# A change to a kernel

A Trainium2 kernel in raw Bass. Each change is traced through the code before it is run; then its result is given, and at the end why.

## The inputs

The reference program's inputs, by name, type and shape:

~~~text
x: float32 [4, 512, 256]
ctx_1024: float32 [4, 1601, 256]
L0_xattn_gamma_media: float32 [256]
L0_xattn_beta_media: float32 [256]
L0_xattn_gamma_lat: float32 [256]
L0_xattn_beta_lat: float32 [256]
L0_xattn_Wq: float32 [256, 1024]
L0_xattn_bq: float32 [1024]
L0_xattn_Wkv: float32 [256, 2048]
L0_xattn_bkv: float32 [2048]
L0_xattn_Wo: float32 [1024, 256]
L0_xattn_bo: float32 [256]
L0_ffn_w_router: float32 [256, 8]
L0_ffn_w1: float32 [8, 256, 1024]
L0_ffn_w2: float32 [8, 1024, 256]
L0_ffn_bias: float32 [1, 1, 256]
L1_xattn_Wq: float32 [256, 256]
L1_xattn_Wk: float32 [256, 256]
L1_xattn_Wv: float32 [256, 256]
L1_ffn_W1: float32 [8, 256, 1024]
L1_ffn_b1: float32 [8, 1024]
L1_ffn_W2: float32 [8, 1024, 256]
L1_ffn_b2: float32 [8, 256]
L1_ffn_Wr: float32 [256, 8]
L1_ffn_br: float32 [8]
~~~

## The kernel

This version passes the check below. Parts that the changes do not touch are left out, as marked.

~~~python
from contextlib import ExitStack
import concourse.bass as bass
from concourse import mybir
F32 = mybir.dt.float32
F16 = mybir.dt.float16
BF16 = mybir.dt.bfloat16
ALU = mybir.AluOpType
ACT = mybir.ActivationFunctionType
AX = mybir.AxisListType
P = 128
B, S, D = 4, 512, 256
M = 1601
KC = D // P
NT = B * S // P
ST = S // P
MT = -(-M // P)
MR = M - (MT - 1) * P
WS = 16.0
# ... lines 19 to 24 left out
def done(per, n, k):
    return (n + 1) * per + k + 1
def rows(j, tiles, last):
    return last if j == tiles - 1 else P
class Chain:
    def __init__(self, eng, sem, base=0, ):
        self.eng, self.sem, self.count, self.base = eng, sem, 0, base
# ... lines 32 to 38 left out
def ring(tiles, size):
    out = [j % size for j in range(tiles)]
    if tiles % size == 1:
        out[-1] = size - 2
    return out
def before(slots, j):
    same = [q for q in range(j) if slots[q] == slots[j]]
    return (0, same[-1]) if same else (-1, max(q for q in range(len(slots)) if slots[q] == slots[j]))
def attention0(nc, X, identf, io):
    KCH = chunks(J0)
    NA = 1 + len(KCH) + ST * len(KCH)
# ... lines 50 to 52 left out
    SCALE = DH0 ** -0.5 / (WS * WS)
    LAG = 2
    PR = ring(JT0, 5)
    SR = ring(JT0, 3)
    R, NS = max(PR) + 1, max(SR) + 1
    TAIL = [LAG + 1, LAG + 2, LAG + 4]
    with ExitStack() as ctx:
        def sb(name, shape, dt):
            return ctx.enter_context(nc.sbuf_tensor("a_" + name, shape, dt))
        def pb(name, shape, dt=F32):
            return ctx.enter_context(nc.psum_tensor("a_" + name, shape, dt))
        used = []
        def sem(name):
            used.append(ctx.enter_context(nc.semaphore("a_" + name)))
            return used[-1]
# ... lines 68 to 91 left out
        mc = sb("mc", [P, 2, ST], F32)
# ... lines 93 to 96 left out
        pf = sb("pf", [P, R, S], F32)
        ph, pl = sb("ph", [P, R, S], F16), sb("pl", [P, R, S], F16)
# ... lines 99 to 103 left out
        psA = [pb(f"psA{i}", [P, 512]) for i in range(2)]
        psS = [pb(f"psS{i}", [P, 512]) for i in range(NS)]
        psO = pb("psO", [P, 512])
        psW = pb("psW", [P, 2, D])
        psM = pb("psM", [P, 512])
        ring4 = psA + psS[0:2]
# ... lines 110 to 124 left out
        s_wH = sem("wH")
        s_wt = sem("wt")
        s_wL = sem("wL")
# ... lines 128 to 130 left out
        s_mc = sem("mc")
        s_mT = sem("mT")
        s_mrow = sem("mrow")
        s_sP = sem("sP")
        s_pF = sem("pF")
        s_pH = sem("pH")
        s_pL = sem("pL")
        s_pv = sem("pv")
# ... lines 139 to 146 left out
        def clear():
            with nc.Block(no_gpsimd_drain=True) as last:
                @last.gpsimd
                def _(g):
# ... lines 151 to 155 left out
        def _(sp):
# ... lines 157 to 172 left out
        def _(g):
# ... lines 174 to 224 left out
        SLOTS = pre_slots()
        NEXT = [[] for _ in range(JT0)]
# ... lines 227 to 231 left out
        NONE = [[] for _ in range(JT0)]
        @block.scalar
        def _(act):
# ... lines 235 to 261 left out
            def pre(n, h, p, what, b=None):
                if what[0] == "T":
                    turn(b, int(what[1:]))
                if what[0] != "A":
                    return
                a = int(what[1:])
                if a > len(KCH):
                    return
                act.wait_ge(s_aP, done(NA, n, a))
                act.nop(nofuse=True)
                if a == 0:
                    act.activation(qh[:, p, :], psA[0][:, :], ACT.Identity,
                                   bias=bq[:, bass.ds(h, 1)]).then_inc(s_aH, 1)
                else:
                    c0, cn = KCH[a - 1]
                    act.activation(kh[:, p, c0:c0 + cn], psA[a % 2][:, 0:cn], ACT.Identity,
                                   bias=bkv[:, bass.ds(h, 1)]).then_inc(s_aH, 1)
            def batch(b, last):
# ... lines 280 to 285 left out
                def main(h, p, slots, with_tail):
                    n = b * H0 + h
                    for j in range(JT0):
                        r = rows(j, JT0, JR0)
                        dn, pj = before(PR, j)
# ... lines 291 to 295 left out
                        act.activation(pf[0:r, PR[j], :], psS[SR[j]][0:r, :], ACT.Exp,
                                       scale=SCALE).then_inc(s_pF, 1)
                        act.wait_ge(s_pv, done(JT0, n + dn, pj))
                        act.activation(ph[0:r, PR[j], :], psS[SR[j]][0:r, :], ACT.Exp,
                                       scale=SCALE).then_inc(s_pH, 1)
# ... lines 301 to 314 left out
        def _(pe):
# ... lines 316 to 350 left out
            def value(b, i):
# ... lines 352 to 359 left out
                for k in range(KC):
                    cs = slice(j * P, j * P + r)
# ... lines 362 to 365 left out
            def pre(n, h, p, what, b=None):
                if what[0] == "T":
                    turn(b, int(what[1:]))
                    return
                if what == "mc":
                    return
                if what == "mT":
                    pe.wait_ge(s_mc, done(1, n, 0))
                    pe.wait_ge(s_rl, done(1, n, 0) - 2)
                    for it in range(ST):
                        ins = pe.transpose(psM[0:1, it * P:(it + 1) * P], mc[:, p, it:it + 1], identf[:, :])
                    ins.then_inc(s_mT, 1)
                    return
                a = int(what[1:])
                ps = psA[a % 2]
                pe.wait_ge(s_aF, done(NA, n, a - 2))
                if a == 0:
                    if isinstance(h, int) and h == 0:
                        pe.wait_ge(s_wL, done(NW, b, NG - 1))
                        pe.wait_ge(s_wl, 3)
                    for k in range(KC):
                        ws = bass.ds(h * DH0, DH0)
                        ins = triple(ps[:, 0:S], wqh[:, k, ws], wql[:, k, ws], xth[:, k, 0:S], xtl[:, k, 0:S],
                                     k == 0, k == KC - 1)
                elif a <= len(KCH):
                    c0, cn = KCH[a - 1]
                    for k in range(KC):
                        ws = bass.ds(h * DH0, DH0)
                        ins = triple(ps[:, 0:cn], wkvh[:, k, ws], wkvl[:, k, ws], xth[:, k, c0:c0 + cn],
                                     xtl[:, k, c0:c0 + cn], k == 0, k == KC - 1)
                else:
                    it, c = divmod(a - 1 - len(KCH), len(KCH))
                    c0, cn = KCH[c]
                    ins = pe.matmul(ps[:, 0:cn], qh[:, p, it * P:(it + 1) * P], kh[:, p, c0:c0 + cn],
                                    start=True, stop=True)
                ins.then_inc(s_aP, 1)
            def batch(b, last):
# ... lines 403 to 405 left out
                def pv(n, h, p, j):
                    r = rows(j, JT0, JR0)
                    vs = bass.ds(h * DH0, DH0)
                    pe.wait_ge(s_pH, done(JT0, n, j))
                    if j == 0:
                        pe.wait_ge(s_oL, done(1, n, 0) - 1)
                    pe.matmul(psO[:, :], vh[0:r, j, vs], ph[0:r, PR[j], :], start=(j == 0), stop=False)
                    pe.matmul(psO[:, :], vl[0:r, j, vs], ph[0:r, PR[j], :], start=False, stop=False)
                    pe.wait_ge(s_pL, done(JT0, n, j))
                    pe.matmul(psO[:, :], vh[0:r, j, vs], pl[0:r, PR[j], :], start=False,
                              stop=(j == JT0 - 1)).then_inc(s_pv, 1)
                def tail(n, h, p, step):
# ... lines 418 to 427 left out
                    for u in range(2):
                        it = 2 * (step - 1) + u
                        cs = slice(it * P, (it + 1) * P)
# ... lines 431 to 433 left out
                def main(h, p, slots, with_tail):
                    n = b * H0 + h
                    for j in range(JT0):
                        r = rows(j, JT0, JR0)
                        js = slice(j * P, j * P + r)
                        dn, pj = before(SR, j)
# ... lines 440 to 468 left out
        def _(v):
# ... lines 470 to 558 left out
            def value(b, i):
# ... lines 560 to 562 left out
                cs = slice(half * 512, half * 512 + 512)
                v.tensor_tensor(vl[0:r, j, cs], ring4[i % 4][0:r, :], vh[0:r, j, cs], ALU.subtract).then_inc(s_wL, 1)
            def pre(n, h, p, what, b=None):
                if what[0] == "T":
                    turn(b, int(what[1:]))
                    return
                if what == "mc":
                    v.wait_ge(s_aF, done(NA, n, NA - 1))
                    v.tensor_reduce(mc[:, p, :], mx[:, p, :, :], AX.X, ALU.max).then_inc(s_mc, 1)
                    return
                if what == "mT":
                    v.wait_ge(s_mT, done(1, n, 0))
                    v.tensor_scalar(mrow[:, p, :], psM[0:1, :], -1.0, None, ALU.mult).then_inc(s_mrow, 1)
                    return
                a = int(what[1:])
                ps = psA[a % 2]
                if a <= len(KCH):
                    v.wait_ge(s_aH, done(1 + len(KCH), n, a))
                    if a == 0:
                        v.scalar_tensor_tensor(ql[:, p, :], ps[:, :], bq[:, bass.ds(h, 1)], qh[:, p, :],
                                               ALU.add, ALU.subtract).then_inc(s_aF, 1)
                    else:
                        c0, cn = KCH[a - 1]
                        v.scalar_tensor_tensor(kl[:, p, c0:c0 + cn], ps[:, 0:cn], bkv[:, bass.ds(h, 1)],
                                               kh[:, p, c0:c0 + cn], ALU.add, ALU.subtract).then_inc(s_aF, 1)
                else:
                    it, c = divmod(a - 1 - len(KCH), len(KCH))
                    c0, cn = KCH[c]
                    v.wait_ge(s_aP, done(NA, n, a))
                    v.tensor_reduce(mx[:, p, it, c:c + 1], ps[:, 0:cn], AX.X, ALU.max).then_inc(s_aF, 1)
            def batch(b, last):
                one, two, three, four_ = ([], [], [], []) if last else norms(b + 1, NST)
                for i in range(NG, NW):
                    value(b, i)
                    q = i - NG
                    todo = one[q:q + 1]
                    if q >= NV // 3:
                        q -= NV // 3
                        per = NV - NV // 3
                        todo = todo + two[q * len(two) // per:(q + 1) * len(two) // per]
# ... lines 603 to 623 left out
                def main(h, p, slots, with_tail):
                    n = b * H0 + h
                    def low(j):
                        r = rows(j, JT0, JR0)
                        dn, pj = before(PR, j)
                        v.wait_ge(s_pH, done(JT0, n, j))
                        v.wait_ge(s_pv, done(JT0, n + dn, pj))
                        v.tensor_tensor(pl[0:r, PR[j], :], pf[0:r, PR[j], :], ph[0:r, PR[j], :],
                                        ALU.subtract).then_inc(s_pL, 1)
# ... lines 633 to 671 left out
def experts(nc, X, identf, io, layer):
    E, F = 8, 1024
    FT = F // P
# ... lines 675 to 680 left out
    MAXC = T // CH
# ... lines 682 to 686 left out
    PR = ring(FT, 4)
    HR = ring(FT, 3)
    GR = 4
    with ExitStack() as ctx:
        tag = f"f{layer}_"
        def sb(name, shape, dt=F32):
            return ctx.enter_context(nc.sbuf_tensor(tag + name, shape, dt))
        def sem(name):
            return ctx.enter_context(nc.semaphore(tag + name))
# ... lines 696 to 737 left out
        psH = [ctx.enter_context(nc.psum_tensor(tag + f"psH{i}", [P, 512], F32)) for i in range(3)]
        psX = ctx.enter_context(nc.psum_tensor(tag + "psX", [P, 512], F32))
        psY = [ctx.enter_context(nc.psum_tensor(tag + f"psY{i}", [P, 512], F32)) for i in range(2 * IT)]
        ring4 = psH + [psX]
# ... lines 742 to 787 left out
        block = ctx.enter_context(nc.Block(no_gpsimd_drain=True))
        NSMALL = 4 if layer else 2
        NCONST = 5 + 2 * E + MAXC + 5
        PIECES, EARLY = FT, 2
        PH = PIECES // 2
        PS = KC * F // PH
# ... lines 794 to 805 left out
        def pe_hidden(pe, L, n, p, e, f):
            dn, pf = before(HR, f)
            pe.wait_ge(L.hF, done(FT, n + dn, pf))
# ... lines 809 to 816 left out
        def pe_output(pe, L, n, p, e, f):
            ds = slice(f * D, (f + 1) * D)
# ... lines 819 to 821 left out
            pe.wait_ge(L.hH, done(FT, n, f))
# ... lines 823 to 826 left out
            pe.wait_ge(L.hL, done(FT, n, f))
# ... lines 828 to 846 left out
        def split_high(act, e, q):
            half, cs = q // PH, slice(q % PH * PS, (q % PH + 1) * PS)
# ... lines 849 to 851 left out
            act.activation(w, stage[:, half, cs], ACT.Copy, scale=WS).then_inc(s_wh, 1)
        def split_low(v, e, q):
            half, cs = q // PH, slice(q % PH * PS, (q % PH + 1) * PS)
            v.wait_ge(s_wh, e * PIECES + q + 1)
            w = [w16[:, bass.ds(e, 1), 2 * half + part, cs].rearrange("p a f -> p (a f)") for part in (0, 1)]
            v.scalar_tensor_tensor(w[1], stage[:, half, cs], WS, w[0], ALU.mult, ALU.subtract).then_inc(s_wl, 1)
        def act_turn(act, L, m, p):
            act.wait_ge(L.xP, m * 2 + p + 3)
            act.activation(xh[:, p, :, :].rearrange("p k t -> p (k t)"), psX[:, :], ACT.Copy).then_inc(L.xH, 1)
        def act_chunk(act, L, m, p, splits):
# ... lines 862 to 865 left out
            for f in range(FT):
                dn, pf = before(PR, f)
                bs = b1e[:, p, f:f + 1] if layer else 0.0
                ps = psH[HR[f]][:, 0:CH]
                act.wait_ge(L.hP, n * FT + f + 1)
                act.wait_ge(L.hU, done(FT, n + dn, pf))
                act.activation(hh[:, PR[f], :], ps, GELU, bias=bs, scale=1.0 / WS).then_inc(L.hH, 1)
                act.wait_ge(L.hL, done(FT, n + dn, pf))
                act.activation(hf[:, PR[f], :], ps, GELU, bias=bs, scale=1.0 / WS).then_inc(L.hF, 1)
# ... lines 875 to 878 left out
        def dve_turn(v, L, m, p):
            v.wait_ge(L.xH, m * 2 + p + 1)
            v.tensor_tensor(xl[:, p, :, :].rearrange("p k t -> p (k t)"), psX[:, :],
                            xh[:, p, :, :].rearrange("p k t -> p (k t)"), ALU.subtract).then_inc(L.xL, 1)
        def dve_bias(v, L, m, p, e, wait=True):
            if wait:
                v.wait_ge(L.hF, done(FT, m * 2 + p - 1, -1))
                v.nop(nofuse=True)
            v.tensor_copy(b1e[:, p, :], b1[:, bass.ds(e, 1), :].rearrange("p a f -> p (a f)")).then_inc(L.b1, 1)
        def dve_chunk(v, L, m, p, take, splits, bias_next):
            n = m * 2 + p
            for f in range(FT):
                dn, pf = before(PR, f)
                v.wait_ge(L.hF, done(FT, n, f))
                v.wait_ge(L.hU, done(FT, n + dn, pf))
                v.tensor_tensor(hl[:, PR[f], :], hf[:, PR[f], :], hh[:, PR[f], :], ALU.subtract).then_inc(L.hL, 1)
# ... lines 895 to 900 left out
            v.wait_ge(L.hU, done(FT, n, FT - 1))
            take(n)
        @block.sync
        def _(sp):
# ... lines 905 to 912 left out
            def load_weights(e, half):
                sp.wait_ge(s_wl, (e + 1) * PIECES - PIECES + (half + 1) * PH)
                if half == 0:
                    src = io[names[1]][bass.ds(e, 1)].rearrange("a (k p) f -> p (a k) f", p=P)
                    dst = stage[:, 0, :].rearrange("p (k f) -> p k f", k=KC)
                else:
                    src = io[names[2]][bass.ds(e, 1)].rearrange("a (f p) d -> p (a f) d", p=P)
                    dst = stage[:, 1, :].rearrange("p (f d) -> p f d", f=FT)
                sp.dma_start(dst, src).then_inc(s_w[half], 16)
# ... lines 922 to 965 left out
        def _(g):
# ... lines 967 to 991 left out
            g.wait_ge(s_const, NCONST)
# ... lines 993 to 1020 left out
        def _(act):
            act.sem_inc(main.hF, FT)
            act.sem_inc(main.hH, FT)
            act.wait_ge(s_small, 16 * NSMALL)
            act.activation(wrh[:, :, :], wr[:, :, :], ACT.Copy, scale=WS).then_inc(s_wr, 1)
            for i in range(GI):
                kk, q = i % KC, i // KC
                act.wait_ge(s_tP, i + 1)
                act.activation(xth[:, kk, q * 512:q * 512 + 512], ring4[i % 4][:, :], ACT.Copy).then_inc(s_tH, 1)
            act.wait_ge(s_sh, 1)
            act.activation(ex[:, :, :], sc2[:, :, :], ACT.Exp).then_inc(s_ex, 1)
# ... lines 1032 to 1051 left out
        def _(pe):
            pe.sem_inc(main.xP, 2)
            pe.sem_inc(main.hU, FT)
            pe.wait_ge(s_const, NCONST)
# ... lines 1056 to 1065 left out
            if layer:
                pe.transpose(psY[1][:, 0:E * FT], b1r[:, :], identf[0:E * FT, 0:E * FT]).then_inc(s_b1, 1)
# ... lines 1068 to 1121 left out
        def _(v):
            v.sem_inc(s_wl, PIECES)
            v.sem_inc(main.xL, 1)
            v.sem_inc(main.hL, FT)
# ... lines 1126 to 1136 left out
            v.wait_ge(s_const, NCONST)
            v.wait_ge(s_small, 16 * NSMALL)
            v.wait_ge(s_wr, 1)
            v.scalar_tensor_tensor(wrl[:, :, :], wr[:, :, :], WS, wrh[:, :, :], ALU.mult,
                                   ALU.subtract).then_inc(s_wr, 1)
# ... lines 1142 to 1148 left out
            for i in range(GI):
                kk, q = i % KC, i // KC
                cs = slice(q * 512, q * 512 + 512)
                v.wait_ge(s_tH, i + 1)
                v.tensor_tensor(xtl[:, kk, cs], ring4[i % 4][:, :], xth[:, kk, cs], ALU.subtract).then_inc(s_tL, 1)
# ... lines 1154 to 1176 left out
            v.tensor_tensor(sc2[:, :, :], lg[:, :, :], wide(m1), ALU.subtract).then_inc(s_sh, 1)
# ... lines 1178 to 1308 left out
def attention1(nc, X, identf, io):
    H, DH = 8, 32
    G = H * DH // P
    HG = H // G
    JT, JR = MT, MR
    KCH = chunks(M)
    NCK = len(KCH)
    NQ = KC * NT // 4 + G * B
    NGC = KC * -(-JT // 4)
    NV0 = NGC + G * NCK
    NW = NV0 + JT
    NA = 1 + ST * (NCK - 1)
# ... lines 1321 to 1332 stand in the diff
        def sem(name):
            return ctx.enter_context(nc.semaphore("c_" + name))
        wf = sb("wf", [P, 3, G, D])
        wth, wtl = sb("wth", [P, 3, KC, D], F16), sb("wtl", [P, 3, KC, D], F16)
        st, mv = sb("st", [P, NT, 6]), sb("mv", [P, NT, 2])
        ve, mhalf, rstd = sb("ve", [P, NT]), sb("mhalf", [P, NT]), sb("rstd", [P, NT])
        qhs, qls = sb("qhs", [P, G, B * S], F16), sb("qls", [P, G, B * S], F16)
        qst = sb("qst", [P, H, B * S], F16)
        ltn = qst[:, 0:H // 2, :].rearrange("p h n -> p (h n)").bitcast(F32).rearrange("p (t c) -> p t c", c=D)
        lth = qst[:, H // 2:H // 2 + KC, :]
        ltl = qst[:, H // 2 + KC:H, :]
        kst = sb("kst", [P, H, M], F16)
        khs, kls = sb("khs", [P, G, M], F16), sb("kls", [P, G, M], F16)
        vst = sb("vst", [P, JT, H, VC], F16)
# ... lines 1347 to 1362 stand in the diff
        s_st = sem("st")
        s_mv = sem("mv")
        s_pool = sem("pool")
        s_rstd = sem("rstd")
# ... lines 1367 to 1372 left out
        s_wH = sem("wH")
        s_wL = sem("wL")
        s_k = [sem(f"k{g}") for g in range(G)]
        s_aP = sem("aP")
        s_aF = sem("aF")
        s_mc = sem("mc")
# ... lines 1379 to 1385 stand in the diff
        s_pv = sem("pv")
        s_oF = sem("oF")
        s_tP = sem("tP")
# ... lines 1389 to 1410 stand in the diff
                sp.dma_start(wf[:, i, :, :], io[name].rearrange("(g p) c -> p g c", p=P)).then_inc(s_w, 16)
            def load_context(b):
                src = io["ctx_1024"][bass.ds(b, 1), :, :].rearrange("a m c -> (a m) c")
                sp.dma_start(cx[:, 0:MT - 1, :],
                             src[0:(MT - 1) * P, :].rearrange("(t p) c -> p t c", p=P)).then_inc(s_cx, 16)
                sp.dma_start(cx[0:MR, MT - 1, :], src[(MT - 1) * P:M, :]).then_inc(s_cx, 16)
            load_context(0)
            sp.wait_ge(s_uL, 3 + NQ)
            for h in range(H):
                r0 = (h % HG) * DH
# ... lines 1421 to 1427 stand in the diff
                        for piece, src in enumerate((khs, kls, khs)):
                            sp.dma_start(kst[piece * DH:(piece + 1) * DH, g * HG + u, :],
                                         src[u * DH:(u + 1) * DH, g, :]).then_inc(s_k[g], 16)
            with sp.Fori(0, B - 1) as b:
# ... lines 1432 to 1436 left out
        def _(g):
            g.memset(mhalf[:, :], -0.5).then_inc(s_const, 1)
            g.wait_ge(s_const, 1)
            g.wait_ge(s_mv, 1)
            g.tensor_scalar(ve[:, :], mv[:, :, 1], EPS, None, ALU.add).then_inc(s_pool, 1)
            g.wait_ge(s_pool, 1)
# ... lines 1443 to 1448 stand in the diff
            g.affine_select(out=fold[0:2 * DH, 0:DH], in_=fold[0:2 * DH, 0:DH], compare_op=ALU.not_equal, fill=1.0,
                            base=0, pattern=[[-1, DH]], channel_multiplier=1).then_inc(s_pool, 1)
            g.wait_ge(s_pool, 2)
            g.affine_select(out=fold[0:2 * DH, 0:DH], in_=fold[0:2 * DH, 0:DH], compare_op=ALU.not_equal, fill=1.0,
                            base=-DH, pattern=[[-1, DH]], channel_multiplier=1).then_inc(s_pool, 1)
            g.wait_ge(s_pool, 3)
# ... lines 1455 to 1472 stand in the diff
                ps = ring4[i % 4]
                if i < 3:
                    act.activation(wth[:, i, :, :].rearrange("p k n -> p (k n)"), ps[:, :], ACT.Copy,
                                   scale=WS).then_inc(s_uH, 1)
                elif i < 3 + KC * NT // 4:
                    k, q = (i - 3) % KC, (i - 3) // KC
                    act.activation(lth[:, k, q * 512:q * 512 + 512], ps[:, :], ACT.Copy).then_inc(s_uH, 1)
                else:
                    u = i - 3 - KC * NT // 4
                    g, b = u % G, u // G
                    act.activation(qhs[:, g, b * S:(b + 1) * S], ps[:, :], ACT.Copy, scale=1.0 / WS).then_inc(s_uH, 1)
            def event(b, i):
                act.wait_ge(s_wP, done(NW, b, i))
                if i < NGC:
                    k, q = i % KC, i // KC
                    n = min(512, M - q * 512)
                    act.activation(cth[:, k, q * 512:q * 512 + n], psA[i % 2][:, 0:n], ACT.Copy).then_inc(s_wH, 1)
                elif i < NV0:
                    g, c = divmod(i - NGC, NCK)
                    c0, cn = KCH[c]
                    act.activation(khs[:, g, c0:c0 + cn], psA[i % 2][:, 0:cn], ACT.Copy,
                                   scale=1.0 / WS).then_inc(s_wH, 1)
# ... lines 1495 to 1522 stand in the diff
                    main(h, True)
                main(H - 1, True, NONE if last else NEXT)
                out_copy(b * H + (H - 1))
            for i in range(NV0):
                event(0, i)
            with act.Fori(0, B - 1) as b:
                batch(b, False)
            batch(B - 1, True)
        @block.tensor
        def _(pe):
# ... lines 1533 to 1540 stand in the diff
                pe.matmul(out, hi, xl_, start=False, stop=False)
                return pe.matmul(out, lo, xh_, start=False, stop=last)
            pe.wait_ge(s_w, 48)
            for i in range(3 + NQ):
                ps = ring4[i % 4]
# ... lines 1546 to 1558 left out
                else:
# ... lines 1560 to 1563 left out
                    ts = slice(b * S, (b + 1) * S)
                    for k in range(KC):
                        ws = slice(g * P, (g + 1) * P)
# ... lines 1567 to 1569 left out
            pe.wait_ge(s_uL, 3 + NQ)
            pe.wait_ge(s_const, NCONST)
            def event(b, i):
                if i == 0:
                    pe.wait_ge(s_aF, (b * H) * NA + NA)
# ... lines 1575 to 1581 stand in the diff
                    pe.wait_ge(s_wL, done(NW, b, i - 2))
                elif i >= NV0 + 4:
                    pe.wait_ge(s_wL, done(NW, b, i - 4))
                if i < NGC:
                    k, q = i % KC, i // KC
                    for u in range(4):
# ... lines 1588 to 1590 left out
                        r = rows(tl, JT, JR)
                        ins = pe.transpose(psA[i % 2][:, u * P:u * P + r], cx[0:r, tl, k * P:(k + 1) * P],
                                           identf[0:r, 0:r])
                elif i < NV0:
                    g, c = divmod(i - NGC, NCK)
                    c0, cn = KCH[c]
                    for k in range(KC):
                        ws = slice(g * P, (g + 1) * P)
                        ins = triple(psA[i % 2][:, 0:cn], wth[:, 1, k, ws], wtl[:, 1, k, ws], cth[:, k, c0:c0 + cn],
                                     ctl[:, k, c0:c0 + cn], k == 0, k == KC - 1)
                else:
                    j = i - NV0
                    r = rows(j, JT, JR)
                    js = slice(j * P, j * P + r)
                    for k in range(KC):
                        ins = triple(ring4[i % 4][0:r, 0:D], cth[:, k, js], ctl[:, k, js], wth[:, 2, k, :],
                                     wtl[:, 2, k, :], k == 0, k == KC - 1)
                ins.then_inc(s_wP, 1)
            def batch(b, last):
# ... lines 1610 to 1616 stand in the diff
                    if what == "mT":
                        pe.wait_ge(s_mc, done(1, n, 0))
                        pe.wait_ge(s_tF, done(1, n, 0) - (0 if first else 1))
                        for it in range(ST):
                            ins = pe.transpose(psM[0:1, it * P:(it + 1) * P], mc[:, it:it + 1], identf[:, :])
                        ins.then_inc(s_mT, 1)
                        return
                    a = what
                    pe.wait_ge(s_aF, done(NA, n, a - 2 if a != 0 else -1))
                    if a == 0:
                        for it in range(ST):
                            c0, cn = KCH[-1]
                            ins = pe.matmul(psA[0][:, it * cn:(it + 1) * cn],
                                            head(qst, h, bass.ds(b * S + it * P, P), KR - 1),
                                            head(kst, h, slice(c0, c0 + cn), KR - 1), start=True, stop=True)
                        ins.then_inc(s_aP, 1)
                        return
                    it, c = divmod(a - 1, NCK - 1)
# ... lines 1635 to 1649 stand in the diff
                        pe.wait_ge(s_tF, done(1, n, 0))
                    else:
                        pe.wait_ge(s_mr, done(1, n, 0) + 1)
                    for it in range(ST):
                        ins = pe.matmul(psM[:, it * (DH + 1):(it + 1) * (DH + 1)], of[:, it * P:(it + 1) * P],
                                        fold[:, :], start=True, stop=True)
# ... lines 1656 to 1679 stand in the diff
                pe.wait_ge(s_q, 3 * H * 16)
                for what in sum(SLOTS, []):
# ... lines 1682 to 1692 stand in the diff
            with pe.Fori(0, B - 1) as b:
                batch(b, False)
            batch(B - 1, True)
        @block.vector
        def _(v):
            v.sem_inc(s_wL, NW)
            v.sem_inc(s_aF, NA)
            v.sem_inc(s_mc, 1)
            v.sem_inc(s_mr, 1)
            v.sem_inc(s_pL, len(VT))
# ... lines 1703 to 1716 left out
            for i in range(3 + NQ):
                ps = ring4[i % 4]
                v.wait_ge(s_uH, i + 1)
                if i < 3:
                    v.scalar_tensor_tensor(wtl[:, i, :, :].rearrange("p k n -> p (k n)"), ps[:, :], WS,
                                           wth[:, i, :, :].rearrange("p k n -> p (k n)"), ALU.mult,
                                           ALU.subtract).then_inc(s_uL, 1)
                elif i < 3 + KC * NT // 4:
                    k, q = (i - 3) % KC, (i - 3) // KC
                    cs = slice(q * 512, q * 512 + 512)
                    v.tensor_tensor(ltl[:, k, cs], ps[:, :], lth[:, k, cs], ALU.subtract).then_inc(s_uL, 1)
                else:
                    u = i - 3 - KC * NT // 4
                    g, b = u % G, u // G
                    cs = slice(b * S, (b + 1) * S)
                    v.scalar_tensor_tensor(qls[:, g, cs], ps[:, :], 1.0 / WS, qhs[:, g, cs], ALU.mult,
                                           ALU.subtract).then_inc(s_uL, 1)
            def event(b, i):
                v.wait_ge(s_wH, done(NW, b, i))
                if i < NGC:
                    k, q = i % KC, i // KC
                    n = min(512, M - q * 512)
                    cs = slice(q * 512, q * 512 + n)
                    v.tensor_tensor(ctl[:, k, cs], psA[i % 2][:, 0:n], cth[:, k, cs], ALU.subtract).then_inc(s_wL, 1)
                elif i < NV0:
                    g, c = divmod(i - NGC, NCK)
                    c0, cn = KCH[c]
                    v.scalar_tensor_tensor(kls[:, g, c0:c0 + cn], psA[i % 2][:, 0:cn], 1.0 / WS,
                                           khs[:, g, c0:c0 + cn], ALU.mult, ALU.subtract).then_inc(s_wL, 1)
# ... lines 1746 to 1751 stand in the diff
            def batch(b, last):
                for i in range(NV0, NW):
                    event(b, i)
                def pre(n, h, what):
                    if what == "mc":
                        v.wait_ge(s_aF, done(NA, n, NA - 1))
                        v.tensor_reduce(mc[:, :], mx[:, :, :], AX.X, ALU.max).then_inc(s_mc, 1)
                        return
                    if what == "mT":
                        v.wait_ge(s_mT, done(1, n, 0))
                        v.tensor_scalar(qst[KR - 1:KR, bass.ds(h, 1), bass.ds(b * S, S)].rearrange("p a n -> p (a n)"),
                                        psM[0:1, :], -1.0, None, ALU.mult).then_inc(s_mr, 1)
                        return
                    v.wait_ge(s_aP, done(NA, n, what))
                    if what == 0:
                        cn = KCH[-1][1]
                        v.tensor_reduce(mx[:, :, NCK - 1], psA[0][:, 0:ST * cn].rearrange("p (t n) -> p t n", n=cn), AX.X,
                                        ALU.max).then_inc(s_aF, 1)
                        return
                    it, c = divmod(what - 1, NCK - 1)
                    c0, cn = KCH[c]
                    v.tensor_reduce(mx[:, it, c:c + 1], psA[what % 2][:, 0:cn], AX.X, ALU.max).then_inc(s_aF, 1)
                def tail(n, h):
                    v.wait_ge(s_tP, done(1, n, 0))
                    pt = psM[:, 0:ST * (DH + 1)].rearrange("p (t n) -> p t n", n=DH + 1)
                    v.reciprocal(rl[:, :], pt[:, :, DH]).then_inc(s_rl, 1)
                    v.wait_ge(s_rl, done(1, n, 0))
                    for it in range(ST):
# ... lines 1780 to 1802 stand in the diff
                main(0, SLOTS, False)
# ... lines 1804 to 1809 stand in the diff
            with v.Fori(0, B - 1) as b:
                batch(b, False)
            batch(B - 1, True)
            v.wait_ge(s_tF, B * H + 2)
def build(nc, io, out, phases):
    with ExitStack() as ctx:
        X = ctx.enter_context(nc.sbuf_tensor("X", [P, NT, D], F32))
        identf = ctx.enter_context(nc.sbuf_tensor("identf", [P, P], F32))
        s_id = ctx.enter_context(nc.semaphore("s_id"))
        s_out = ctx.enter_context(nc.semaphore("s_out"))
        s_x = ctx.enter_context(nc.semaphore("s_x"))
        with nc.Block(no_gpsimd_drain=True) as block:
            @block.sync
            def _(sp):
# ... lines 1824 to 1826 left out
            def _(g):
# ... lines 1828 to 1840 left out
        with nc.Block(no_gpsimd_drain=True) as block:
            @block.sync
            def _(sp):
# ... lines 1844 to 1864 left out
~~~

## The check

Each version is built for the chip and then run in the instruction-level simulator with its race detector on. The run must end, and the outputs must be finite and agree with the reference within bounds. A version can fail by a data race, a semaphore race, a deadlock, NaN or inf, wrong values, a read of memory that it has not written, or a refusal by the build. The simulator fills memory that was never written with NaN and refuses most reads of bytes that still belong to an earlier tile. The race detector takes semaphore waits and drains, with what follows from them, as order. Queue order serves between TensorE's matmuls and transposes, except in the row-tile case below; on another engine it does not order a compute instruction's write after an earlier compute instruction's read, whatever the distance. It also counts as data races, when nothing orders them, two engines on one PSUM bank and 32-partition quadrant, reads included; two matmuls from different row tiles of one tiling mode into one bank and quadrant; and two Pool instructions in which different Q7 cores both read or both write the same 16 partitions, the cores being counted from each operand's start partition. A wait on an engine's compute instruction covers its earlier compute instructions. Most reads of SBUF or PSUM bytes last written under another tensor's name are refused, padding included.

## Change 1, to the kernel above

~~~diff
--- before.py
+++ after.py
@@ -1321,12 +1321,17 @@
     SCALE = DH ** -0.5
     KR = 3 * DH + 1
     VC = 2 * DH + 1
-    LAG = 5
-    PR = ring(JT, 7)
-    SR = ring(JT, 4)
-    R, NS = max(PR) + 1, max(SR) + 1
-    VT = [2, 6, 10]
-    GT = [j for j in range(JT) if j not in VT]
+    UT = [[2 * u, 2 * u + 1] for u in range(JT // 2)] + [[JT - 1]]
+    U = len(UT)
+    LAG = 3
+    PR = ring(U, 4)
+    SR = ring(U, 2)
+    R = max(PR) + 1
+    FU = [3]
+    FT = [j for u in FU for j in UT[u]]
+    VT = [U - 1]
+    GT = [u for u in range(U) if u not in VT + FU]
+    EX = [u for u in range(U) if u not in FU]
     with ExitStack() as ctx:
         def sb(name, shape, dt=F32):
             return ctx.enter_context(nc.sbuf_tensor("c_" + name, shape, dt))
@@ -1347,16 +1352,17 @@
         cx = sb("cx", [P, JT, D])
         cth, ctl = sb("cth", [P, KC, M], F16), sb("ctl", [P, KC, M], F16)
         mx, mc = sb("mx", [P, ST, NCK]), sb("mc", [P, ST])
-        pf = sb("pf", [P, R, S])
-        ph, pl = sb("ph", [P, R, S], F16), sb("pl", [P, R, S], F16)
+        pf = sb("pf", [P, R, 2, S])
+        ph, pl = sb("ph", [P, R, 2, S], F16), sb("pl", [P, R, 2, S], F16)
+        vf = sb("vf", [P, len(FT), H, VC])
         of = sb("of", [VC, S])
         fold = sb("fold", [VC, DH + 1])
         rl = sb("rl", [P, ST])
         psA = [ctx.enter_context(nc.psum_tensor(f"c_psA{i}", [P, 512], F32)) for i in range(2)]
-        psS = [ctx.enter_context(nc.psum_tensor(f"c_psS{i}", [P, 512], F32)) for i in range(NS)]
+        psS = [ctx.enter_context(nc.psum_tensor(f"c_psS{i}", [P, 2, 512], F32)) for i in range(2)]
         psO = ctx.enter_context(nc.psum_tensor("c_psO", [P, 512], F32))
         psM = ctx.enter_context(nc.psum_tensor("c_psM", [P, 512], F32))
-        ring4 = psA + psS[0:2]
+        ring4 = psA + [psS[0][:, 0, :], psS[0][:, 1, :]]
         s_const = sem("const")
         s_w = sem("w")
         s_cx = sem("cx")
@@ -1379,7 +1385,6 @@
         s_mT = sem("mT")
         s_mr = sem("mr")
         s_sP = sem("sP")
-        s_pF = sem("pF")
         s_pH = sem("pH")
         s_pL = sem("pL")
         s_pG = sem("pG")
@@ -1389,22 +1394,26 @@
         s_rl = sem("rl")
         s_tF = sem("tF")
         block = ctx.enter_context(nc.Block(no_gpsimd_drain=True))
-        NCONST = 6
+        NCONST = 8
         names = ("L1_xattn_Wq", "L1_xattn_Wk", "L1_xattn_Wv")
-        def wait_low(eng, n, j):
-            if j in VT:
-                eng.wait_ge(s_pL, done(len(VT), n, VT.index(j)))
-            else:
-                eng.wait_ge(s_pG, done(len(GT), n, GT.index(j)))
-        SLOTS = [[] for _ in range(JT)]
+        def wait_low(eng, n, u):
+            if u in VT:
+                eng.wait_ge(s_pL, done(len(VT), n, VT.index(u)))
+            elif u in GT:
+                eng.wait_ge(s_pG, done(len(GT), n, GT.index(u)))
+        def part(t, u):
+            if len(UT[u]) == 2:
+                return t[:, :, :]
+            return t[0:JR, 0, :]
+        SLOTS = [[] for _ in range(U)]
         for a in range(NA):
-            SLOTS[a * 10 // NA].append(a)
-        SLOTS[10].append("mc")
-        SLOTS[11].append("mT")
-        NEXT = [[] for _ in range(JT)]
+            SLOTS[min(a // 3, 3) if a < 11 else 4].append(a)
+        SLOTS[5].append("mc")
+        SLOTS[6].append("mT")
+        NEXT = [[] for _ in range(U)]
         for i in range(NV0):
-            NEXT[i * JT // NV0].append(f"W{i}")
-        NONE = [[] for _ in range(JT)]
+            NEXT[i * U // NV0].append(f"W{i}")
+        NONE = [[] for _ in range(U)]
         @block.sync
         def _(sp):
             for i, name in enumerate(names):
@@ -1421,7 +1430,7 @@
                 for piece, src in enumerate((qhs, qhs, qls)):
                     sp.dma_start(qst[piece * DH:(piece + 1) * DH, h, :], src[r0:r0 + DH, h // HG, :]).then_inc(s_q, 16)
             def stack_keys(b):
-                sp.wait_ge(s_sP, (b * H) * JT + JT)
+                sp.wait_ge(s_sP, (b * H) * U + U)
                 for g in range(G):
                     sp.wait_ge(s_wL, done(NW, b, NGC + (g + 1) * NCK - 1))
                     for u in range(HG):
@@ -1443,6 +1452,7 @@
             g.tensor_tensor(rstd[:, :], ve[:, :], mhalf[:, :], ALU.pow).then_inc(s_rstd, 1)
             g.wait_ge(s_rstd, 1)
             for i, (t, val) in enumerate(((kst[3 * DH:KR, :, :], 1.0), (vst[:, :, :, 2 * DH:VC], WS),
+                                          (vf[:, :, :, DH:2 * DH], 0.0), (vf[:, :, :, 2 * DH:VC], WS),
                                           (fold[:, :], 0.0), (fold[2 * DH:VC, DH:DH + 1], 1.0))):
                 g.memset(t, val).then_inc(s_const, 1)
                 g.wait_ge(s_const, i + 2)
@@ -1455,18 +1465,16 @@
             g.sem_inc(s_const, 1)
             g.sem_inc(s_pG, len(GT))
             with g.Fori(0, B * H) as n:
-                for j in GT:
-                    r = rows(j, JT, JR)
-                    dn, pj = before(PR, j)
-                    g.wait_ge(s_pH, done(JT, n, j))
-                    g.wait_ge(s_pv, done(JT, n + dn, pj))
-                    g.tensor_tensor(pl[0:r, PR[j], :], pf[0:r, PR[j], :], ph[0:r, PR[j], :],
+                for u in GT:
+                    dn, pu = before(PR, u)
+                    g.wait_ge(s_pH, done(U, n, u))
+                    g.wait_ge(s_pv, done(U, n + dn, pu))
+                    g.tensor_tensor(part(pl[:, PR[u]], u), part(pf[:, PR[u]], u), part(ph[:, PR[u]], u),
                                     ALU.subtract).then_inc(s_pG, 1)
         @block.scalar
         def _(act):
             act.sem_inc(s_wH, NW)
-            act.sem_inc(s_pF, JT)
-            act.sem_inc(s_pH, JT)
+            act.sem_inc(s_pH, U)
             act.sem_inc(s_oF, 1)
             for i in range(3 + NQ):
                 act.wait_ge(s_uP, i + 1)
@@ -1495,28 +1503,35 @@
                 else:
                     j = i - NV0
                     r = rows(j, JT, JR)
+                    if j in FT:
+                        act.activation(vf[0:r, FT.index(j), 0:HG, 0:DH],
+                                       ring4[i % 4][0:r, 0:P].rearrange("p (h d) -> p h d", d=DH),
+                                       ACT.Copy).then_inc(s_wH, 1)
+                        return
                     act.activation(vst[0:r, j, :, 0:DH], ring4[i % 4][0:r, 0:D].rearrange("p (h d) -> p h d", d=DH),
                                    ACT.Copy).then_inc(s_wH, 1)
             def batch(b, last):
                 for i in range(NV0, NW):
                     event(b, i)
                 def out_copy(n):
-                    act.wait_ge(s_pv, done(JT, n, JT - 1))
+                    act.wait_ge(s_pv, done(U, n, U - 1))
                     act.wait_ge(s_tP, done(1, n, 0) - 1)
                     act.activation(of[:, :], psO[0:VC, :], ACT.Copy).then_inc(s_oF, 1)
                 def main(h, with_tail, slots=NONE):
                     n = b * H + h
-                    for j in range(JT):
-                        r = rows(j, JT, JR)
-                        dn, pj = before(PR, j)
-                        if with_tail and j == LAG:
+                    for u in range(U):
+                        dn, pu = before(PR, u)
+                        if with_tail and u == LAG:
                             out_copy(n - 1)
-                        act.wait_ge(s_sP, done(JT, n, j))
-                        wait_low(act, n + dn, pj)
-                        act.activation(pf[0:r, PR[j], :], psS[SR[j]][0:r, :], ACT.Exp, scale=SCALE).then_inc(s_pF, 1)
-                        act.wait_ge(s_pv, done(JT, n + dn, pj))
-                        act.activation(ph[0:r, PR[j], :], psS[SR[j]][0:r, :], ACT.Exp, scale=SCALE).then_inc(s_pH, 1)
-                        for what in slots[j]:
+                        act.wait_ge(s_sP, done(U, n, u))
+                        act.wait_ge(s_pv, done(U, n + dn, pu))
+                        exp = act.activation(part(pf[:, PR[u]], u), part(psS[SR[u]], u), ACT.Exp, scale=SCALE)
+                        if u in FU:
+                            exp.then_inc(s_pH, 1)
+                        else:
+                            act.activation(part(ph[:, PR[u]], u), part(psS[SR[u]], u), ACT.Exp,
+                                           scale=SCALE).then_inc(s_pH, 1)
+                        for what in slots[u]:
                             event(b + 1, int(what[1:]))
                 main(0, False)
                 with act.Fori(1, H - 1) as h:
@@ -1533,8 +1548,8 @@
             pe.sem_inc(s_wP, NW)
             pe.sem_inc(s_aP, NA)
             pe.sem_inc(s_mT, 1)
-            pe.sem_inc(s_sP, JT)
-            pe.sem_inc(s_pv, JT)
+            pe.sem_inc(s_sP, U)
+            pe.sem_inc(s_pv, U)
             pe.sem_inc(s_tP, 1)
             def triple(out, hi, lo, xh_, xl_, first=True, last=True):
                 pe.matmul(out, hi, xh_, start=first, stop=False)
@@ -1575,7 +1590,7 @@
                     pe.wait_ge(s_cx, b * 32 + 32)
                 elif i == NV0:
                     pe.wait_ge(s_wL, done(NW, b, NV0 - 1))
-                    pe.wait_ge(s_pH, (b * H) * JT + JT)
+                    pe.wait_ge(s_pH, (b * H) * U + U)
                 elif i == NGC:
                     pe.wait_ge(s_wL, done(NW, b, NGC - 1))
                 elif i < NV0 and i >= 2:
@@ -1610,7 +1625,7 @@
                 for i in range(NV0, NW):
                     event(b, i)
                 def head(t, h, cs, r=P):
-                    return t[0:r, bass.ds(h, 1), cs].rearrange("p a n -> p (a n)")
+                    return t[0:r, h, cs]
                 def pre(n, h, what, first=False):
                     if what == "mc":
                         return
@@ -1635,15 +1650,24 @@
                     c0, cn = KCH[c]
                     pe.matmul(psA[a % 2][:, 0:cn], head(qst, h, bass.ds(b * S + it * P, P), KR - 1),
                               head(kst, h, slice(c0, c0 + cn), KR - 1), start=True, stop=True).then_inc(s_aP, 1)
-                def pv(n, h, j):
+                def pv(n, h, u, k):
+                    j = UT[u][k]
                     r = rows(j, JT, JR)
-                    w = vst[0:r, j, bass.ds(h, 1), :].rearrange("p a n -> p (a n)")
-                    pe.wait_ge(s_pH, done(JT, n, j))
+                    if k == 0:
+                        pe.wait_ge(s_pH, done(U, n, u))
                     if j == 0:
                         pe.wait_ge(s_oF, done(1, n, 0) - 1)
-                    pe.matmul(psO[0:VC, :], w, ph[0:r, PR[j], :], start=(j == 0), stop=False)
-                    wait_low(pe, n, j)
-                    pe.matmul(psO[0:VC, :], w, pl[0:r, PR[j], :], start=False, stop=(j == JT - 1)).then_inc(s_pv, 1)
+                    if u in FU:
+                        w = vf[0:r, FT.index(j), h, :]
+                        ins = pe.matmul(psO[0:VC, :], w, pf[0:r, PR[u], k, :], start=(j == 0), stop=(j == JT - 1))
+                    else:
+                        w = vst[0:r, j, h, :]
+                        pe.matmul(psO[0:VC, :], w, ph[0:r, PR[u], k, :], start=(j == 0), stop=False)
+                        if k == 0:
+                            wait_low(pe, n, u)
+                        ins = pe.matmul(psO[0:VC, :], w, pl[0:r, PR[u], k, :], start=False, stop=(j == JT - 1))
+                    if j == UT[u][-1]:
+                        ins.then_inc(s_pv, 1)
                 def tail(n, last=False):
                     pe.wait_ge(s_oF, done(1, n, 0))
                     if last:
@@ -1656,24 +1680,33 @@
                     ins.then_inc(s_tP, 1)
                 def main(h, slots, with_tail):
                     n = b * H + h
-                    for j in range(JT):
-                        r = rows(j, JT, JR)
-                        dn, pj = before(SR, j)
-                        pe.wait_ge(s_pH, done(JT, n + dn, pj))
-                        if j == 0:
+                    for u in range(U):
+                        dn, pu = before(SR, u)
+                        pe.wait_ge(s_pH, done(U, n + dn, pu))
+                        if u == 0:
                             pe.wait_ge(s_mr, done(1, n, 0))
-                        pe.matmul(psS[SR[j]][0:r, :], head(kst, h, slice(j * P, j * P + r), KR),
-                                  head(qst, h, bass.ds(b * S, S), KR), start=True, stop=True).then_inc(s_sP, 1)
-                        for what in slots[j]:
-                            if slots is NEXT:
-                                event(b + 1, int(what[1:]))
-                            else:
-                                pre(n + 1, h + 1, what)
-                        if j >= LAG:
-                            pv(n, h, j - LAG)
-                        elif with_tail:
-                            pv(n - 1, h - 1, JT - LAG + j)
-                        if with_tail and j == LAG + 1:
+                        for k, j in enumerate(UT[u]):
+                            r = rows(j, JT, JR)
+                            ins = pe.matmul(psS[SR[u]][0:r, k, :], head(kst, h, slice(j * P, j * P + r), KR),
+                                            head(qst, h, bass.ds(b * S, S), KR), start=True, stop=True)
+                        ins.then_inc(s_sP, 1)
+                        todo = list(slots[u])
+                        def fill(count):
+                            for _ in range(min(count, len(todo))):
+                                what = todo.pop(0)
+                                if slots is NEXT:
+                                    event(b + 1, int(what[1:]))
+                                else:
+                                    pre(n + 1, h + 1, what)
+                        fill(2 if u == LAG else 1)
+                        if u >= LAG or with_tail:
+                            m, g, q = (n, h, u - LAG) if u >= LAG else (n - 1, h - 1, U - LAG + u)
+                            pv(m, g, q, 0)
+                            fill(1)
+                            if len(UT[q]) == 2:
+                                pv(m, g, q, 1)
+                        fill(len(todo))
+                        if with_tail and u == LAG:
                             tail(n - 1)
                 pe.wait_ge(s_wL, done(NW, b, NW - 1))
                 pe.wait_ge(s_k[0], (b + 1) * (3 * HG * 16))
@@ -1682,11 +1715,12 @@
                     pre(b * H, 0, what, True)
                 pe.wait_ge(s_k[1], (b + 1) * (3 * HG * 16))
                 main(0, SLOTS, False)
-                with pe.Fori(1, H - 1) as h:
+                for h in range(1, H - 1):
                     main(h, SLOTS, True)
                 main(H - 1, NONE if last else NEXT, True)
-                for j in range(JT - LAG, JT):
-                    pv(b * H + (H - 1), H - 1, j)
+                for u in range(U - LAG, U):
+                    for k in range(len(UT[u])):
+                        pv(b * H + (H - 1), H - 1, u, k)
                 tail(b * H + (H - 1), True)
             for i in range(NV0):
                 event(0, i)
@@ -1746,6 +1780,10 @@
                 else:
                     j = i - NV0
                     r = rows(j, JT, JR)
+                    if j in FT:
+                        v.tensor_copy(vf[0:r, FT.index(j), HG:H, 0:DH],
+                                      ring4[i % 4][0:r, P:D].rearrange("p (h d) -> p h d", d=DH)).then_inc(s_wL, 1)
+                        return
                     v.tensor_tensor(vst[0:r, j, :, DH:2 * DH],
                                     ring4[i % 4][0:r, 0:D].rearrange("p (h d) -> p h d", d=DH),
                                     vst[0:r, j, :, 0:DH], ALU.subtract).then_inc(s_wL, 1)
@@ -1780,23 +1818,24 @@
                         xs = X[:, bass.ds(b * ST + it, 1), bass.ds(h * DH, DH)].rearrange("p a c -> p (a c)")
                         ins = v.scalar_tensor_tensor(xs, pt[:, it, 0:DH], rl[:, it:it + 1], xs, ALU.mult, ALU.add)
                     ins.then_inc(s_tF, 1)
+                def low(n, u):
+                    dn, pu = before(PR, u)
+                    v.wait_ge(s_pH, done(U, n, u))
+                    v.wait_ge(s_pv, done(U, n + dn, pu))
+                    v.tensor_tensor(part(pl[:, PR[u]], u), part(pf[:, PR[u]], u), part(ph[:, PR[u]], u),
+                                    ALU.subtract).then_inc(s_pL, 1)
                 def main(h, slots, with_tail):
                     n = b * H + h
-                    for slot in range(JT):
-                        j = slot - 2
-                        if j in VT:
-                            r = rows(j, JT, JR)
-                            dn, pj = before(PR, j)
-                            v.wait_ge(s_pH, done(JT, n, j))
-                            v.wait_ge(s_pv, done(JT, n + dn, pj))
-                            v.tensor_tensor(pl[0:r, PR[j], :], pf[0:r, PR[j], :], ph[0:r, PR[j], :],
-                                            ALU.subtract).then_inc(s_pL, 1)
+                    for slot in range(U):
+                        u = (slot - 1) % U
+                        if u in VT and (slot > 0 or with_tail):
+                            low(n if slot > 0 else n - 1, u)
                         for what in slots[slot]:
                             if slots is NEXT:
                                 event(b + 1, int(what[1:]))
                             else:
                                 pre(n + 1, h + 1, what)
-                        if with_tail and slot == LAG + 2:
+                        if with_tail and slot == LAG:
                             tail(n - 1, h - 1)
                 for what in sum(SLOTS, []):
                     pre(b * H, 0, what)
@@ -1804,6 +1843,7 @@
                 with v.Fori(1, H - 1) as h:
                     main(h, SLOTS, True)
                 main(H - 1, NONE if last else NEXT, True)
+                low(b * H + (H - 1), U - 1)
                 tail(b * H + (H - 1), H - 1)
             for i in range(NV0):
                 event(0, i)
~~~

### Trace

1. The hunks, in the diff's order.
- Constants: tiles j become units `UT`; `PR`, `SR`, `FU`, `FT`, `VT`, `GT` change.
- Buffers: `pf`, `ph`, `pl` gain a pair axis; `vf` is new; `psS` becomes two two-bank tensors; `ring4` is re-pointed.
- Semaphores: `s_pF` goes; `NCONST` is 8; `wait_low`, `part`, `SLOTS` and `NEXT` are per unit.
- Sync: the `s_sP` threshold. Pool: two memsets of `vf`, and a loop over units.
- Scalar: initial counts, the `vf` event, and a `main` without `wait_low`.
- Tensor: `pv(n,h,u,k)`, `fill`, a Python loop over heads.
- Vector: the `vf` event, `low` one slot late, and a closing `low`.

2. Numbers: M=1601 gives JT=13, JR=65, U=7, `UT[6]=[12]`. `ring(7,4)` is 0,1,2,3,0,1,2. `ring(7,2)` has remainder 1, so its last entry becomes size-2=0, giving 0,1,0,1,0,1,0. `FT=[6,7]`, `VT=[6]`, `GT=[0,1,2,4,5]`. `EX` is unused.

3. PSUM: psA takes 2 banks, psS 2×2, psO 1 and psM 1, eight in all. Each matmul writes `psS[SR[u]][0:r, k, :]`, 512 fp32, one bank. The activation reads [P,2,512] over two banks; the Trainium skill's advanced-details page says one instruction may read several PSUM banks. SBUF grows by 2048 (`pf`), 2048 (`ph` and `pl`) and 4160 (`vf`) bytes; the printed buffers come to about 196 KB, against roughly 213 KB usable, so space closes.

4. Constants on Pool: one increment for `mhalf`, six memsets, one `sem_inc`: 8, which is `NCONST`. The wait `i + 2` follows each memset. Who writes `vf`? Pool writes columns 32:64 with 0 and 64 with WS. Scalar writes columns 0:32 of heads 0–3, Vector those of heads 4–7. PE waits `s_const` and `s_wL` through NW-1 before `main`. Each Vector event waits `s_wH`, so Scalar's half is covered too. The scale is that of `vst`: the high copy there is also an unscaled copy of the WS-scaled product, and zeros stand for the low part.

5. Do Scalar and Vector collide on the PSUM bank of a `vf` event? `v.wait_ge(s_wH, done(NW, b, i))` precedes the copy, so they run in turn. Is `vf` of the last batch still being read? Scalar waits `s_wP` of an event issued on PE after all old `pv` matmuls, and a wait on a PE instruction covers earlier ones. Both close.

6. Removed `wait_low` on Scalar: can `pf` be overwritten while Pool or Vector reads it? Scalar waits `s_pv, done(U, n + dn, pu)`. That increment sits on the last tile of the old unit's `pv`, issued after PE's `wait_low` on `s_pG` or `s_pL`. Pool read, then `s_pG`, then PE, then `s_pv`, then Scalar is a chain. Slot 3 belongs to u=3 only; PE reads `pf` directly there and `s_pv` follows. Without `s_pF`, PE and Pool wait `s_pH`; its exp into `ph` follows the exp into `pf` on one engine, so the wait covers both, and for u=3 the increment is on the `pf` exp itself.

7. Slots of `pl`: u=2 (Pool) and u=6 (Vector) share slot 2. Pool at u=2 waits `s_pv` of (n-1,6); Vector at u=6 waits that of (n,2). Each previous reader on PE is finished. Rows for u=6 are 0:65 of half 0 everywhere: QK, exp, subtraction and `pv`. Nothing unwritten is read.

8. psS reuse: QK of u waits `s_pH` of the previous unit in its slot; u=0 waits (n-1,6), u=1 waits (n-1,5), whose count at n=0 is 6 against an initial 7. Half 1 of psS[0] was last read at u=4, before u=6. As `ring4[2]` and `ring4[3]` it is covered at `i == NV0` by `s_pH ≥ b*H*U+U`.

9. Middle head, looking for a cycle. PE at u=0: QK0, pre 0, pv(n-1,4,0), pre 1, pv(n-1,4,1), pre 2. Pre 2 needs Vector's pre 0, which stands behind `low(n-1,6)`; that needs `s_pH` of (n-1,6), already needed by QK0. At u=1 pv(n-1,5); at u=2 pv(n-1,6), whose `s_pL` comes from Vector's slot 0. At u=3 Scalar does `out_copy(n-1)`, needing `s_pv` of (n-1,6), issued at u=2. PE's pv(n,0) then gets `s_oF`. Scalar's u=4 needs pv(n,0), issued at PE's u=3, before QK6 needs that exp. Scalar's u=6 needs pv(n,2), issued at u=5. No cycle.

10. Tails: PE `tail(n-1)` at u=3 waits `s_oF` and `s_mr`, already met by QK0. Vector's tail stands at slot 3 after pre 9 and 10, both filled by PE before its tail. "mT" of n+1 is in slot 6 on both, after tail n-1. `low` for u=6: head 0 by head 1's slot 0, and so on to head 6 by head 7; head 7 by the closing `low`. Each head increments `s_pL` once.

11. Last head of a batch with `NEXT`. `chunks` is left out; taking four chunks, NV0=16 and the slots hold 0–2, 3–4, 5–6, 7–9, 10–11, 12–13, 14–15. Event 2 waits Vector's event 0, behind Scalar's exp 0, which needs pv(n-1,4), issued just before. At u=3 `fill(2)` issues 7 and 8 ahead of pv(n,0); event 8 waits event 7's `s_wL`. Scalar's event 7 follows `out_copy(n-1)` and exp 3, needing pv(n-1,6), pv(n-1,3) and QK3, all issued. Event 12 needs Scalar's event 10 after exp 4, which needs pv(n,0), issued at u=3. This closes.

12. Operands: the u=3 matmul has both operands fp32, like the existing `of` by `fold` product, into one psO bank, with `start` false since j is 6 or 7. Contractions of 65, 96, 97 and 128 rows all exceed 64, so no smaller row tiles arise. With PE's Python head loop, `t[0:r, h, cs]` takes an integer h; every caller passes one. The names `m, g, q` in `main` are local.

13. Pool's consecutive subtractions all start at partition 0, so each core keeps to its own 16 partitions. Semaphores keep one incrementing engine each.

14. Forecast: no fault stands. The riskiest access is Scalar's overwrite of `pf` without `wait_low`; `act.wait_ge(s_pv, done(U, n + dn, pu))` closes it through PE's own wait. The left-out `chunks` and builder limits leave a remainder of doubt. The version should pass.

Verdict before the run: it passes the check (chance of passing: 84 in 100).

### Result

The version passed the check.

## Why change 1 passed

A near version failed with a semaphore race:

~~~text
SemaphoreRace: DVE (I-17220) increments semaphore 201:c_wL from 51 to 52 and is not ordered after PE (I-14525)'s wait for it >= 49, which can be met by DVE (I-17208) (incremented it to 49) and also by this update: on hardware the wait may pass after either.
~~~

From that version to this one:

~~~diff
--- before.py
+++ after.py
@@ -1504,6 +1504,10 @@
                     j = i - NV0
                     r = rows(j, JT, JR)
-                    dst = vf[0:r, FT.index(j), :, 0:DH] if j in FT else vst[0:r, j, :, 0:DH]
-                    act.activation(dst, ring4[i % 4][0:r, 0:D].rearrange("p (h d) -> p h d", d=DH),
+                    if j in FT:
+                        act.activation(vf[0:r, FT.index(j), 0:HG, 0:DH],
+                                       ring4[i % 4][0:r, 0:P].rearrange("p (h d) -> p h d", d=DH),
+                                       ACT.Copy).then_inc(s_wH, 1)
+                        return
+                    act.activation(vst[0:r, j, :, 0:DH], ring4[i % 4][0:r, 0:D].rearrange("p (h d) -> p h d", d=DH),
                                    ACT.Copy).then_inc(s_wH, 1)
             def batch(b, last):
@@ -1778,5 +1782,6 @@
                     r = rows(j, JT, JR)
                     if j in FT:
-                        v.sem_inc(s_wL, 1)
+                        v.tensor_copy(vf[0:r, FT.index(j), HG:H, 0:DH],
+                                      ring4[i % 4][0:r, P:D].rearrange("p (h d) -> p h d", d=DH)).then_inc(s_wL, 1)
                         return
                     v.tensor_tensor(vst[0:r, j, :, DH:2 * DH],
~~~

The risky place is the `vf` event on Vector. PE lets the `ring4` banks turn over on `s_wL`: `pe.wait_ge(s_wL, done(NW, b, i - 4))`. That count means "event i-4 has finished" only if no later event's increment can arrive before those of the events up to i-4.

In the near version Vector ran a bare `v.sem_inc(s_wL, 1)` for `j in FT`. The message's numbers fit `NV0` = 16 and `NW` = 29 with b=0: 52 is event 22 (j=6, the first in `FT`), and 49 is event 19, awaited by PE's event 23. Likely these are the instructions named. Before event 22, Vector waits only for Scalar's event 22, which follows PE's event 22, whose wait covers Vector's event 18. Subtractions 19 to 21 may still be running. With the count at 48, the bare increment makes 49, and PE may write `ring4[3]` under event 19's read.

The Trainium skill's PSUM page gives the rule: a sequencer instruction does not wait for earlier engine instructions to complete; an engine-attached increment fires on completion. The message shows the checker holds to this.

Here `v.tensor_copy(...)` copies heads `HG:H` and carries `.then_inc(s_wL, 1)`, so its increment fires at that copy's completion. The simulator pass settles nothing about the chip.

The trace in hindsight. The forecast was right. Step 5 came nearest: it quoted `v.wait_ge(s_wH, done(NW, b, i))` and the copy, and closed the bank conflict. No step asked whether the `s_wL` increment rides on an engine instruction, which is what the near version got wrong; step 13 checked only that each semaphore has one incrementing engine.

Step 10 is false in "waits `s_oF` and `s_mr`, already met by QK0": QK0 meets only `s_mr` (n+2); `s_oF` is met by pv(n,0), which waits for n+1 just before the tail.

Step 11 assumed four chunks because `chunks` is left out; 49 and 52 in the message fit `NV0` = 16, hence four. The pass settles the doubt about `chunks` and the builder's limits for the build and simulator.

To carry over. When a change takes away an engine's work for an event but keeps its count, check whether the increment rides on an engine instruction or is a bare `sem_inc`, which can overtake that engine's unfinished work and meet another engine's lower wait.
